# A change to a kernel

A Trainium2 kernel in raw Bass. Each change is traced through the code before it is run; then its result is given, and at the end why.

## The inputs

From the reference program:

~~~python
kernel_name = 'mk_recurrent_d1_jaxref_r8_6f15f0'
~~~

The reference program's inputs, by name, type and shape:

~~~text
L0_attn_x: float32 [2, 1024, 256]
L0_attn_Wq: float32 [2048, 256]
L0_attn_Wk: float32 [512, 256]
L0_attn_Wv: float32 [512, 256]
L0_attn_Wo: float32 [256, 2048]
L0_attn_qn_w: float32 [128]
L0_attn_kn_w: float32 [128]
L0_ffn_in_gamma: float32 [256]
L0_ffn_in_beta: float32 [256]
L0_ffn_agg_w: float32 [256, 256]
L0_ffn_agg_b: float32 [256]
L0_ffn_pn_gamma: float32 [256]
L0_ffn_pn_beta: float32 [256]
L0_ffn_d1_w: float32 [256, 1024]
L0_ffn_d1_b: float32 [1024]
L0_ffn_d2_w: float32 [1024, 256]
L0_ffn_d2_b: float32 [256]
L0_ffn_bc_w: float32 [256, 256]
L0_ffn_bc_b: float32 [256]
L0_ffn_gate_w: float32 [256, 256]
L0_ffn_gate_b: float32 [256]
L0_ffn_out_gamma: float32 [256]
L0_ffn_out_beta: float32 [256]
~~~

## The kernel

This version passes the check below. Parts that the changes do not touch are left out, as marked.

~~~python
import concourse.bass as bass
from concourse import mybir
from contextlib import ExitStack
F32 = mybir.dt.float32
F32R = mybir.dt.float32r
BF16 = mybir.dt.bfloat16
ALU = mybir.AluOpType
ACT = mybir.ActivationFunctionType
AX = mybir.AxisListType
BATCH, T, D = 2, 1024, 256
HEADS, KV, DH = 16, 4, 128
G = HEADS // KV
WINDOW = 64
HID, K_STEPS = 1024, 4
TILES = BATCH * T // 128
STEPS = TILES * KV
DC = D // 128
HC = HID // 128
REP = 64
TPB = T // 128
PAIRS = TILES // 2
EPS_X, EPS_N, EPS_R = 1e-5, 1e-6, 1e-6
Q_P, Q_K, Q_V, Q_G, JOBS = (0, 2, 4, 6), 1, 3, 5, 7
def build(nc, x, wq, wk, wv, wo, gw, aggw, d1w, d2w, bcw, cols, bcrow, rows128, gbrow, rope, masks, ident, out):
    ctx = ExitStack()
    with ctx:
        def sb(name, shape, dt=F32):
            return ctx.enter_context(nc.sbuf_tensor(name, shape, dt))
        def pb(name, shape=(128, 512)):
            return ctx.enter_context(nc.psum_tensor(name, list(shape), F32))
        def sem(name):
            return ctx.enter_context(nc.semaphore(name))
# ... lines 33 to 38 left out
        gb_sel = sb("gb_sel", [128, 128], F32R)
        store = sb("store", [128, 4 * 1024])
        t1 = [store[:, 512 * k:512 * k + 512] for k in (0, 1)]
        t2 = [store[:, 512 * k:512 * k + 512] for k in (2, 3)]
        qT = [store[:, 512 * k:512 * k + 512] for k in (4, 5)]
        prob = [store[:, 512 * k:512 * k + 512] for k in (6, 7)]
        cosq, sinq, cosk, sink = (sb(f"rope{k}", [128, TPB, DH]) for k in range(4))
        bc128 = sb("bc128", [128, 2 * D + 2 * DH])
        out_gamma, out_beta = bc128[:, 0:D], bc128[:, D:2 * D]
        maskt = [sb(f"mask{k}", [128, 2, 128], BF16) for k in (0, 1)]
        identf = sb("identf", [128, 128])
        neghalf, eps_x, eps_n, eps_r = (sb(n, [128, 4]) for n in ("neghalf", "eps_x", "eps_n", "eps_r"))
        hb = sb("hb", [128, BATCH, D])
        d1_s = sb("d1_s", [128, DC, HID])
        d2_s = sb("d2_s", [128, HC, D])
        colv = sb("colv", [128, HC + 8 * DC])
        mean_w = sb("mean_w", [128, 128])
        f_cent, f_sq, f_sc, f_t, th, thb = (sb(n, [128, DC, 2]) for n in ("f_cent", "f_sq", "f_sc", "f_t", "th", "thb"))
# ... lines 57 to 75 left out
        kt1, kt2 = kt[:, 0:512], kt[:, 512:1024]
# ... lines 77 to 88 left out
        grs = sb("grs", [128, 1])
        junk = sb("junk", [128, 512], BF16)
        ss = [sb(f"ss{k}", [128, G]) for k in (0, 1)]
        sse = [sb(f"sse{k}", [128, G]) for k in (0, 1)]
        rq = [sb(f"rq{k}", [128, G]) for k in (0, 1)]
        r2 = [sb(f"r2{k}", [128, 2, 2]) for k in (0, 1)]
        mx = [sb(f"mx{k}", [128, 4]) for k in (0, 1)]
        nb = [sb(f"nb{k}", [128, 4]) for k in (0, 1)]
        rsum = [sb(f"rsum{k}", [128, 4]) for k in (0, 1)]
        rinv = [sb(f"rinv{k}", [128, 4]) for k in (0, 1)]
        pT = [sb(f"pT{k}", [128, 2, 2, 2, 128], F32R) for k in (0, 1)]
        cT = [sb(f"cT{k}", [128, 2, G, 2, 64], F32R) for k in (0, 1)]
        PA = [pb("pa0"), pb("pa1")]
        TR = [pb("tr0"), pb("tr1")]
        SC = [pb("sc0"), pb("sc1")]
        CT = pb("ct")
        OU = pb("ou")
        F_MEAN, F_VAR = OU[:, 0:2], OU[:, 2:4]
        f_out = [bank[:, :].rearrange("p (m r b) -> p m r b", r=REP, b=2) for bank in (OU, CT)]
        F_TH = f_out[0][:, 0:DC, 0, :]
        d1_b = colv[:, 0:HC]
        in_gamma, in_beta, pn_gamma, pn_beta, agg_b, d2_b = (
            colv[:, HC + DC * k:HC + DC * k + DC].unsqueeze(2).to_broadcast([128, DC, 2]) for k in range(6))
        x_last = colv[:, HC + 6 * DC:HC + 8 * DC].rearrange("p (c b) -> p c b", b=2)
        l_mask = [sem("l_mask0"), sem("l_mask1")]
        l_b128, l_gb, l_ident, l_cols, l_agg, l_d1, l_d2, l_bc, l_bcb = (
            sem(n) for n in ("l_b128", "l_gb", "l_ident", "l_cols", "l_agg", "l_d1", "l_d2", "l_bc", "l_bcb"))
        l_x = [sem("l_x0"), sem("l_x1")]
        l_xr = [sem("l_xr0"), sem("l_xr1")]
        l_vlow = [sem("l_vlow0"), sem("l_vlow1")]
        l_vup = [sem("l_vup0"), sem("l_vup1")]
        st_out = [sem("st_out0"), sem("st_out1")]
        a_whi, d_wlo, p_init, d_tab, d_one = (sem(n) for n in ("a_whi", "d_wlo", "p_init", "d_tab", "d_one"))
        f_dve, f_act, f_pe, f_pool = sem("f_dve"), sem("f_act"), sem("f_pe"), sem("f_pool")
        f_link, f_ve, f_gam, f_thb = sem("f_link"), sem("f_ve"), sem("f_gam"), sem("f_thb")
        pe_xT, pe_pa, pe_T, pe_kT, pe_S, pe_X, pe_C, pe_O = (
            sem(n) for n in ("pe_xT", "pe_pa", "pe_T", "pe_kT", "pe_S", "pe_X", "pe_C", "pe_O"))
        a_xhi, a_qT, a_ssq, a_kss, a_vhi, a_kT, a_pt, a_exp, a_ct, a_gate, a_silu = (
            sem(n) for n in ("a_xhi", "a_qT", "a_ssq", "a_kss", "a_vhi", "a_kT", "a_pt", "a_exp", "a_ct",
                             "a_gate", "a_silu"))
        d_lst, d_lmv, d_xn, d_xlo, d_rope, d_krope, d_kadd, d_vlo, d_r2, d_mx, d_nb, d_pt, d_ct, d_rinv = (
            sem(n) for n in ("d_lst", "d_lmv", "d_xn", "d_xlo", "d_rope", "d_krope", "d_kadd", "d_vlo", "d_r2", "d_mx",
                             "d_nb", "d_pt", "d_ct", "d_rinv"))
        d_gu, d_gst, d_gmv, d_g1, d_g2, d_gg, d_out = (
            sem(n) for n in ("d_gu", "d_gst", "d_gmv", "d_g1", "d_g2", "d_gg", "d_out"))
        p_lve, p_lrs, p_add, p_sse, p_r, p_norm, p_kve, p_kr, p_k, p_gy, p_gve, p_grs, p_fin = (
            sem(n) for n in ("p_lve", "p_lrs", "p_add", "p_sse", "p_r", "p_norm", "p_kve", "p_kr",
                             "p_k", "p_gy", "p_gve", "p_grs", "p_fin"))
        quarter = [store[:, 1024 * k:1024 * k + 1024] for k in range(4)]
        after_d = [w[:, :, :].rearrange("p a b -> p (a b)")[:, 1024 * k:1024 * k + 1024] for w in (d1_s, d2_s) for k in (0, 1)]
        def wq_parts(g):
            return wq[:, g], Wq[:, 0, g], Wq[:, 1, g]
        chunks = [(*wq_parts(0), quarter[0]), (wk, Wk[:, 0], Wk[:, 1], quarter[1]),
# ... lines 142 to 146 left out
        W_Q, W_K, W_V, W_G, W_O = (0, 3, 4, 6), 1, 2, 5, (7, 8, 9, 10)
        NW = len(chunks)
        l_w = [sem(f"l_w{k}") for k in range(NW)]
        l_cos, l_sin = sem("l_cos"), sem("l_sin")
        def staged(k):
            src, hi, _, place = chunks[k]
            return place[:, 0:hi.shape[1] * hi.shape[2]].rearrange("p (a b) -> p a b", b=hi.shape[2])
        block = ctx.enter_context(nc.Block())
        def exists(s, lag=0):
            return not isinstance(s, int) or 0 <= s - lag < STEPS
        def tile_exists(n):
            return not isinstance(n, int) or 0 <= n < TILES
        def later(n, least=1):
            return not isinstance(n, int) or n >= least
        def wait(eng, s, n):
            if later(n):
                eng.wait_ge(s, n)
        def program(engine, slot):
            for k in range(8):
                slot(0, k, k)
            with engine.Fori(1, PAIRS - 1) as i:
                for k in range(8):
                    slot(i, k, 8 * i + k)
            for k in range(8 + 8):
                slot(PAIRS - 1 + k // 8, k % 8, 8 * (PAIRS - 1) + k)
        @block.sync
        def _(sp):
            sp.dma_start(colv[:, :], cols).then_inc(l_cols, 16)
            sp.dma_start(xt[0][:, :], x[0, 0:128, :]).then_inc(l_x[0], 16)
            sp.dma_start(identf[:, :], ident).then_inc(l_ident, 16)
            sp.dma_start(agg_s[:, :, :], aggw).then_inc(l_agg, 16)
            def load_w(k):
                sp.dma_start(staged(k), chunks[k][0]).then_inc(l_w[k], 16)
            load_w(0)
            load_w(1)
            sp.dma_start(d1_s[:, :, :], d1w).then_inc(l_d1, 16)
            sp.dma_start(bc128[:, :], rows128.partition_broadcast(128)).then_inc(l_b128, 16)
            for k, sem_r in ((0, l_cos), (1, l_sin)):
                sp.dma_start(quarter[2 + k].rearrange("p (m d) -> p m d", d=DH), rope[:, k, :, :]).then_inc(sem_r, 16)
            sp.dma_start(gbr[0:1, :], gbrow).then_inc(l_gb, 16)
            sp.dma_start(gbr[32:33, :], gbrow).then_inc(l_gb, 16)
            load_w(2)
            sp.dma_start(d2_s[:, :, :], d2w).then_inc(l_d2, 16)
            sp.wait_ge(d_wlo, 1)
            load_w(3)
            sp.wait_ge(d_wlo, 2)
            load_w(4)
            sp.dma_start(xt[1][:, :], x[0, 128:256, :]).then_inc(l_x[1], 16)
            for k in (0, 1):
                sp.dma_start(maskt[k][:, :, :], masks[:, k, :, :]).then_inc(l_mask[k], 16)
            sp.dma_start(bc_s[:, :, :], bcw).then_inc(l_bc, 16)
            sp.dma_start(bcb, bcrow.partition_broadcast(128)).then_inc(l_bcb, 16)
            sp.wait_ge(d_tab, 1)
            load_w(5)
            load_w(6)
            def slot(i, k, s):
                par, j, n = k // 4, k % 4, 2 * i + k // 4
                own = isinstance(i, int)
                if j == 0 and tile_exists(n) and (not own or n + 2 < TILES):
                    sp.wait_ge(d_xn, n + 1)
                    nxt = n + 2
                    sp.dma_start(xt[par][:, :], x.rearrange("b t d -> (b t) d")[bass.ds(nxt * 128, 128), :])\
                        .then_inc(l_x[par], 16)
                if j == 2 and tile_exists(n):
                    sp.wait_ge(d_vlo, n + 1)
                    wait(sp, pe_C, 4 * n - 4)
                    sp.dma_start(Vb[par][0:64, :, :].bitcast(F32), Va[par][0:64, :, :].bitcast(F32)).then_inc(l_vlow[par], 16)
                if j == 3 and tile_exists(n):
                    wait(sp, pe_C, 4 * n)
                    sp.wait_ge(d_vlo, n + 1)
                    sp.dma_start(Vb[1 - par][64:128, :, :].bitcast(F32), Va[par][64:128, :, :].bitcast(F32)).then_inc(l_vup[par], 16)
                if j == 3 and (not own or n >= 2):
                    sp.wait_ge(p_fin, n - 1)
                    prev = n - 2
                    sp.dma_start(out.rearrange("b t d -> (b t) d")[bass.ds(prev * 128, 128), :], xr[par][:, :])\
                        .then_inc(st_out[par], 16)
                if j == 3 and tile_exists(n):
                    if later(n, 2):
                        sp.wait_ge(st_out[par], 16 * i)
                    sp.dma_start(xr[par][:, :], x.rearrange("b t d -> (b t) d")[bass.ds(n * 128, 128), :])\
                        .then_inc(l_xr[par], 16)
                if k == 6 and (not own or i < PAIRS - 1):
                    sp.wait_ge(d_mx, 8 * i + 4)
                    sp.dma_start(maskt[0][:, :, :], masks[:, bass.ds((i + 1) % (TPB // 2), 1), :, :]
                                 .rearrange("p e u n -> p (e u) n")).then_inc(l_mask[0], 16)
                if own and s == 3:
                    sp.wait_ge(f_pe, 8 + 4 * (K_STEPS - 1))
                    load_w(W_O[0])
                    load_w(W_O[1])
                    sp.wait_ge(f_pe, 9 + 4 * (K_STEPS - 1))
                    load_w(W_O[2])
                    load_w(W_O[3])
            program(nc.sync, slot)
            for par in (0, 1):
                sp.wait_ge(l_vup[par], 16 * PAIRS)
                sp.wait_ge(st_out[par], 16 * PAIRS)
        @block.tensor
        def _(pe):
            def f_mean(dst, src, ready):
                pe.wait_ge(f_dve, ready)
                for c in range(DC):
                    last = nc.tensor.matmul(dst, mean_w[:, :], src[:, c, :], start=(c == 0), stop=(c == DC - 1))
                last.then_inc(f_pe, 1)
            def f_product(w, src, n_in, n_out):
                for m in range(n_out):
                    for c in range(n_in):
                        last = nc.tensor.matmul(f_out[m // 4][:, m % 4], w[:, c, 128 * m:128 * m + 128],
                                                src[:, c, :].unsqueeze(1).to_broadcast([128, REP, 2]),
                                                start=(c == 0), stop=(c == n_in - 1))
                last.then_inc(f_pe, 1)
            def step_mean(k):
                f_mean(F_MEAN, th, 5 + 4 * k)
            def step_var(k):
                f_mean(F_VAR, f_sq, 6 + 4 * k)
            def step_d1(k):
                pe.wait_ge(l_d1, 16)
                pe.wait_ge(f_dve, 7 + 4 * k)
                f_product(d1_s, f_t, DC, HC)
            def step_d2(k):
                pe.wait_ge(l_d2, 16)
                pe.wait_ge(f_act, k + 1)
                f_product(d2_s, hT, HC, DC)
            def broadcast_rows():
                pe.wait_ge(l_bc, 16)
                pe.wait_ge(f_dve, 6 + 4 * K_STEPS)
                for b in range(BATCH):
                    for c in range(DC):
                        last = nc.tensor.matmul(OU[:, D * b:D * b + D], thB[:, b, c, :], bc_s[:, c, :],
                                                start=(c == 0), stop=(c == DC - 1))
                last.then_inc(f_pe, 1)
            def x_turn(n, par):
                pe.wait_ge(d_xn, n + 1)
                for c in range(DC):
                    last = nc.tensor.transpose(TR[1][:, 128 * c:128 * c + 128], xn[par][:, 128 * c:128 * c + 128],
                                               identf[:, :])
                last.then_inc(pe_xT, 1)
            def product(dst, par, w, start):
                for c in range(DC):
                    for p, q in ((0, 0), (0, 1), (1, 0)):
                        last = nc.tensor.matmul(dst, xT[par][:, p, c, :], w[:, q, c, :],
                                                start=(start and c == 0 and p + q == 0),
                                                stop=(c == DC - 1 and p == 1))
                last.then_inc(pe_pa, 1)
            pe.wait_ge(p_init, 5)
            pe.wait_ge(l_cols, 16)
            for c in range(DC):
                last = nc.tensor.matmul(F_MEAN, mean_w[:, :], x_last[:, c, :], start=(c == 0), stop=(c == DC - 1))
# ... lines 294 to 296 left out
            f_mean(F_VAR, f_sq, 3)
            pe.wait_ge(l_agg, 16)
            pe.wait_ge(f_dve, 4)
            f_product(agg_s, f_t, DC, DC)
            pe.wait_ge(l_ident, 16)
            x_turn(0, 0)
            def slot(i, k, s):
# ... lines 304 to 307 left out
                if exists(s, 2):
                    t = s - 2
                    pe.wait_ge(p_add, t + 1)
                    if j == 0:
                        wait(pe, d_pt, t - 1)
# ... lines 313 to 321 left out
                if exists(s, 4):
# ... lines 323 to 325 left out
                    it = i if k >= 4 else i - 1
                    pe.wait_ge(l_vlow[pt], 16 * (it + 1))
                    wait(pe, l_vup[1 - pt], 16 * (it + pt))
                    wait(pe, d_ct, t)
                    for u in range(2):
                        V = (Vb, Va)[u][pt]
# ... lines 332 to 339 left out
                if j == 2 and tile_exists(n):
                    pe.wait_ge(p_k, n + 1)
                    wait(pe, d_pt, 4 * n - 1)
                    for h in range(KV):
# ... lines 344 to 366 left out
                if exists(s, 2):
                    t = s - 2
                    jt, pt = (k - 2) % 4, ((k - 2) // 4) % 2
                    nt = n if j >= 2 else n - 1
                    it = i if k >= 2 else i - 1
                    pe.wait_ge(a_qT, t + 1)
                    pe.wait_ge(a_kT, nt + 1)
                    wait(pe, a_exp, t - 1)
                    bank = SC[k % 2]
                    keys = kTb[pt][:, jt, :].rearrange("p (a c) -> p a c", c=64)
                    for p in range(2):
                        for u in range(2):
                            at = 128 * (2 * p + u)
                            kk = keys[:, 0:2, :] if u else keys[:, 0:3:2, :]
                            last = nc.tensor.matmul(bank[:, at:at + 128].rearrange("p (a c) -> p a c", a=2),
                                                    qT[k % 2][:, at:at + 128], kk, start=True, stop=True)
                    last.then_inc(pe_S, 1)
                if exists(s, 3):
                    t = s - 3
                    pe.wait_ge(p_norm, t + 1)
                    if j == 0 and tile_exists(n):
                        pe.wait_ge(d_xlo, n + 1)
# ... lines 389 to 411 left out
                if tile_exists(n):
# ... lines 413 to 419 left out
                            pe.wait_ge(d_wlo, W_V + 1)
                        pe.wait_ge(a_kss, n + 1)
                        product(PA[(par + Q_V) % 2][:, :], par, Wv, True)
                    if j == 2:
                        if first:
                            pe.wait_ge(d_wlo, W_G + 1)
                            pe.wait_ge(d_one, 1)
                        pe.wait_ge(d_vlo, n + 1)
                        dst = PA[(par + Q_G) % 2][:, 0:D]
                        nc.tensor.matmul(dst, gb_sel[:, :], gb_part[:, :], start=True, stop=False)
                        product(dst, par, Wg, False)
                if j == 3 and tile_exists(n + 1):
                    pe.wait_ge(a_qT, 4 * n + 2)
# ... lines 433 to 437 left out
        def _(act):
            def w_hi(k):
                act.wait_ge(l_w[k], 16)
                nc.scalar.activation(chunks[k][1], staged(k), ACT.Identity).then_inc(a_whi, 1)
            def x_hi(n, par):
                nc.scalar.activation(xT[par][:, 0, :, :], TR[1][:, 0:D].rearrange("p (c t) -> p c t", c=DC),
                                     ACT.Identity).then_inc(a_xhi, 1)
            def gelu(k):
                act.wait_ge(f_dve, 8 + 4 * k)
                nc.scalar.activation(hT[:, :, :], zz[:, :, :], ACT.Gelu).then_inc(f_act, 1)
            w_hi(0)
            w_hi(1)
            def slot(i, k, s):
# ... lines 451 to 459 left out
                if exists(s, 2):
                    t = s - 2
                    act.wait_ge(pe_T, t + 1)
                    wait(act, pe_S, t - 1)
                    nc.scalar.activation(qT[k % 2], TR[1 if j == 3 else 0][:, :], ACT.Identity).then_inc(a_qT, 1)
                if j == 2 and tile_exists(n):
                    act.wait_ge(pe_kT, n + 1)
# ... lines 467 to 478 left out
                if exists(s, 1):
                    t = s - 1
                    jt, pt = (k - 1) % 4, ((k - 1) // 4) % 2
                    act.wait_ge(d_rope, t + 1)
                    wait(act, p_sse, t - 1)
                    wait(act, a_ssq, t)
                    for h in range(G):
# ... lines 486 to 489 left out
                if j == 1 and tile_exists(n):
                    act.wait_ge(d_krope, n + 1)
                    wait(act, p_kve, n)
                    wait(act, a_kss, n)
                    for h in range(KV):
# ... lines 495 to 504 left out
                if j == 3 and tile_exists(n):
                    act.wait_ge(pe_pa, JOBS * n + Q_G + 1)
                    wait(act, d_gu, n)
                    nc.scalar.activation(gth[:, :], PA[(par + Q_G) % 2][:, 0:D], ACT.Tanh, scale=0.5).then_inc(a_gate, 1)
                if exists(s, 3):
                    t = s - 3
# ... lines 511 to 515 left out
                if exists(s, 2):
                    t = s - 2
                    act.wait_ge(d_nb, t + 1)
                    wait(act, pe_X, t - 1)
                    for c in range(4):
                        last = nc.scalar.activation(prob[k % 2][:, 128 * c:128 * c + 128],
                                                    SC[k % 2][:, 128 * c:128 * c + 128], ACT.Exp,
                                                    bias=nb[k % 2][:, c:c + 1], scale=r2[k % 2][:, c // 2, c % 2:c % 2 + 1],
                                                    accum_out=rsum[k % 2][:, c:c + 1])
                    last.then_inc(a_exp, 1)
                if j == 3 and tile_exists(n - 1):
                    act.wait_ge(d_g2, n)
                    wait(act, d_gg, n - 1)
                    nc.scalar.activation(gsl[:, :], gz[:, :], ACT.Tanh, scale=0.5).then_inc(a_silu, 1)
                if net:
                    gelu(k)
# ... lines 532 to 536 left out
        def _(pool):
            def rsqrt(dst, tmp, src, eps, s_tmp, n_tmp, s_dst):
                p, w = tmp.shape[0], tmp.shape[-1]
                nc.gpsimd.tensor_tensor(tmp, src, eps[0:p, 0:w], ALU.add).then_inc(s_tmp, 1)
                pool.wait_ge(s_tmp, n_tmp)
                nc.gpsimd.tensor_tensor(dst, tmp, neghalf[0:p, 0:w], ALU.pow).then_inc(s_dst, 1)
            nc.gpsimd.memset(eps_x[:, :], EPS_X)
            nc.gpsimd.memset(eps_n[:, :], EPS_N)
            nc.gpsimd.memset(eps_r[:, :], DH * EPS_R)
            nc.gpsimd.memset(neghalf[:, :], -0.5).then_inc(p_init, 1)
            nc.gpsimd.memset(kTb[0][:, :, 128:192], 0.0).then_inc(p_init, 1)
            nc.gpsimd.memset(Vb[0][:, :, :].bitcast(F32), 0.0).then_inc(p_init, 1)
            nc.gpsimd.memset(gb_part[:, :].bitcast(F32), 0.0).then_inc(p_init, 1)
            nc.gpsimd.memset(gb_sel[:, :].bitcast(F32), 0.0)
            nc.gpsimd.memset(mean_w[:, :], 1.0 / D).then_inc(p_init, 1)
            pool.wait_ge(p_init, 5)
            pool.wait_ge(d_lmv, 1)
            rsqrt(lrs[:, :], lve[:, :], lmv[:, 1:2], eps_x, p_lve, 1, p_lrs)
            def f_root(m):
                pool.wait_ge(f_ve, m + 1)
                nc.gpsimd.tensor_tensor(frs[:, :], fve[:, :], neghalf[:, 0:2], ALU.pow).then_inc(f_pool, 1)
            for m in range(3):
                f_root(m)
            def slot(i, k, s):
                par, j, n = k // 4, k % 4, 2 * i + k // 4
                if exists(s, 3):
                    t = s - 3
                    pool.wait_ge(d_rinv, t + 1)
                    p3 = prob[(k - 3) % 2].rearrange("p (c n) -> p c n", c=4)
                    nc.gpsimd.tensor_tensor(p3, p3, rinv[(k - 3) % 2][:, :].unsqueeze(2).to_broadcast([128, 4, 128]),
                                            ALU.mult).then_inc(p_norm, 1)
                if isinstance(s, int) and s in (1, 2):
                    f_root(2 + s)
                if exists(s, 1):
                    t = s - 1
                    q = (k - 1) % 2
                    pool.wait_ge(d_rope, t + 1)
                    nc.gpsimd.tensor_tensor(t1[q], t1[q], t2[q], ALU.add).then_inc(p_add, 1)
                    pool.wait_ge(a_ssq, t + 1)
                    wait(pool, d_r2, t - 1)
                    rsqrt(rq[q][:, :], sse[q][:, :], ss[q][:, :], eps_r, p_sse, t + 1, p_r)
                if j == 0 and tile_exists(n - 1):
                    pool.wait_ge(d_gu, n)
                    wait(pool, d_g1, n - 1)
                    nc.gpsimd.tensor_tensor(gy[:, :], gu[:, :], xn[1 - par][:, :], ALU.add).then_inc(p_gy, 1)
                if j == 0 and tile_exists(n + 1):
                    pool.wait_ge(d_lmv, n + 2)
                    rsqrt(lrs[:, :], lve[:, :], lmv[:, 1:2], eps_x, p_lve, n + 2, p_lrs)
                if j == 1 and tile_exists(n):
                    pool.wait_ge(a_kss, n + 1)
                    rsqrt(kr2[:, :], kr[:, :], kss[:, :], eps_r, p_kve, n + 1, p_kr)
                    pool.wait_ge(d_kadd, n + 1)
                    pool.wait_ge(p_kr, n + 1)
                    k3 = kt1[:, :].rearrange("p (h d) -> p h d", h=KV)
                    nc.gpsimd.tensor_tensor(k3, k3, kr2[:, :].unsqueeze(2).to_broadcast([128, KV, DH]),
                                            ALU.mult).then_inc(p_k, 1)
                if j == 2 and tile_exists(n - 1):
                    pool.wait_ge(d_gmv, n)
                    rsqrt(grs[:, :], gve[:, :], gmv[:, 1:2], eps_n, p_gve, n, p_grs)
                if j == 3 and (not isinstance(n, int) or n >= 2):
                    pool.wait_ge(d_out, n - 1)
                    pool.wait_ge(l_xr[par], 16 * i)
                    nc.gpsimd.tensor_tensor(xr[par][:, :], so[:, :], xr[par][:, :], ALU.add).then_inc(p_fin, 1)
                if isinstance(s, int) and s == 3:
                    f_root(5)
            program(nc.gpsimd, slot)
        @block.vector
        def _(dve):
            chain = [0]
            def link(ins):
                chain[0] += 1
                ins.then_inc(f_link, 1)
                dve.wait_ge(f_link, chain[0])
            def w_lo(k):
                dve.wait_ge(a_whi, k + 1)
                _, hi, lo, _ = chunks[k]
                nc.vector.tensor_tensor(lo, staged(k), hi.bitcast(F32), ALU.subtract).then_inc(d_wlo, 1)
            def x_lo(n, par):
                dve.wait_ge(a_xhi, n + 1)
                nc.vector.tensor_tensor(xT[par][:, 1, :, :], TR[1][:, 0:D].rearrange("p (c t) -> p c t", c=DC),
                                        xT[par][:, 0, :, :].bitcast(F32), ALU.subtract).then_inc(d_xlo, 1)
            def x_stats(n, par):
                nc.vector.bn_stats(lst[:, :], xt[par][:, :]).then_inc(d_lst, 1)
                dve.wait_ge(l_x[0], 16)
                dve.wait_ge(d_lst, n)
                nc.vector.bn_aggr(lmv[:, :], lst[:, :]).then_inc(d_lmv, 1)
            def x_norm(n, par):
                dve.wait_ge(p_lrs, n + 1)
                dve.wait_ge(d_lmv, n + 1)
                nc.vector.tensor_scalar(xn[par][:, :], xt[par][:, :], lmv[:, 0:1], lrs[:, 0:1], ALU.subtract,
                                        ALU.mult).then_inc(d_xn, 1)
            def over_rows(v):
                return v.unsqueeze(1).to_broadcast([128, DC, 2])
            def f_center(src, n_pe):
                dve.wait_ge(f_pe, n_pe)
                link(nc.vector.tensor_tensor(f_cent[:, :, :], src, over_rows(F_MEAN), ALU.subtract))
                nc.vector.tensor_tensor(f_sq[:, :, :], f_cent[:, :, :], f_cent[:, :, :], ALU.mult).then_inc(f_dve, 1)
            def f_scale(dst, m, n_pe, gamma, beta, eps):
                dve.wait_ge(f_pe, n_pe)
                nc.vector.tensor_scalar(fve[:, :], F_VAR, eps, None, ALU.add).then_inc(f_ve, 1)
                if gamma is None:
                    dve.wait_ge(f_pool, m + 1)
                    nc.vector.tensor_tensor(dst[:, :, :], f_cent[:, :, :], over_rows(frs[:, :]), ALU.mult).then_inc(f_dve, 1)
                    return
                nc.vector.tensor_tensor(f_sc[:, :, :], f_cent[:, :, :], gamma, ALU.mult).then_inc(f_gam, 1)
                dve.wait_ge(f_pool, m + 1)
                dve.wait_ge(f_gam, m)
                link(nc.vector.tensor_tensor(f_sc[:, :, :], f_sc[:, :, :], over_rows(frs[:, :]), ALU.mult))
                nc.vector.tensor_tensor(dst[:, :, :], f_sc[:, :, :], beta, ALU.add).then_inc(f_dve, 1)
            def step_center(k):
                f_center(th[:, :, :], 6 + 4 * k)
                nc.vector.tensor_tensor(thb[:, :, :], th[:, :, :], d2_b, ALU.add).then_inc(f_thb, 1)
            def step_scale(k):
                f_scale(f_t, 2 + k, 7 + 4 * k, pn_gamma, pn_beta, EPS_N)
            def step_hidden(k):
                dve.wait_ge(f_pe, 8 + 4 * k)
                for half in (0, 1):
                    own_m = slice(HC // 2 * half, HC // 2 * half + HC // 2)
                    last = nc.vector.tensor_tensor(zz[:, own_m, :], f_out[half][:, :, 0, :],
                                                   d1_b[:, own_m].unsqueeze(2).to_broadcast([128, HC // 2, 2]), ALU.add)
                last.then_inc(f_dve, 1)
            def step_thought(k):
                dve.wait_ge(f_thb, k + 1)
                dve.wait_ge(f_pe, 9 + 4 * k)
                nc.vector.tensor_tensor(th[:, :, :], F_TH, thb[:, :, :],
                                        ALU.add).then_inc(f_dve, 1)
            def copy_thought():
                dve.wait_ge(f_dve, 5 + 4 * K_STEPS)
                nc.vector.tensor_copy(thB[:, :, :, :], th[:, :, :].rearrange("p c b -> p b c").unsqueeze(3)
                                      .to_broadcast([128, BATCH, DC, 128])).then_inc(f_dve, 1)
            def broadcast_half():
                dve.wait_ge(l_bcb, 16)
                link(nc.vector.tensor_scalar(bcb, bcb, 0.5, None, ALU.mult))
                dve.wait_ge(f_pe, 6 + 4 * K_STEPS)
                link(nc.vector.scalar_tensor_tensor(out=hb[:, :, :], in0=OU[:, :].rearrange("p (b d) -> p b d", b=BATCH),
                                                    scalar=0.5, in1=bcb.unsqueeze(1).to_broadcast([128, BATCH, D]),
                                                    op0=ALU.mult, op1=ALU.add))
            def gate_bias():
                dve.wait_ge(l_gb, 32)
                dve.wait_ge(p_init, 5)
                link(nc.vector.tensor_copy(gbh[32:33, :], gbr[32:33, :]))
                nc.vector.tensor_copy(gb_part[0:1, :], gbr[0:1, :])
                nc.vector.tensor_tensor(gb_part[32:33, :], gbr[32:33, :], gbh[32:33, :].bitcast(F32), ALU.subtract)
                nc.vector.memset(gb_sel[0:1, :].bitcast(F32), 1.0)
                nc.vector.memset(gb_sel[32:33, :].bitcast(F32), 1.0).then_inc(d_one, 1)
            w1 = bc128[:, 2 * D:2 * D + 2 * DH]
            def rope_weights():
                dve.wait_ge(l_b128, 16)
                nc.vector.tensor_scalar(w1[:, 0:DH], w1[:, 0:DH], 1.0, None, ALU.add)
                link(nc.vector.tensor_scalar(w1[:, DH:2 * DH], w1[:, DH:2 * DH], 1.0, DH ** 0.5, ALU.add, ALU.mult))
            def rope_table(part, q, loaded):
                dve.wait_ge(loaded, 16)
                w = w1[:, DH * q:DH * q + DH].rearrange("p (a d) -> p a d", a=2)
                if part:
                    w = w[:, ::-1, :]
                tab = ((cosq, cosk), (sinq, sink))[part][q]
                raw = quarter[2 + part].rearrange("p (m a d) -> p m a d", a=2, d=DH // 2)
                return nc.vector.tensor_tensor(tab[:, :, :].rearrange("p m (a d) -> p m a d", a=2), raw,
                                               w.unsqueeze(1).to_broadcast([128, TPB, 2, DH // 2]), ALU.mult)
            dve.wait_ge(l_cols, 16)
            f_center(x_last, 1)
            dve.wait_ge(l_x[0], 16)
            link(nc.vector.bn_stats(lst[:, :], xt[0][:, :]))
            nc.vector.bn_aggr(lmv[:, :], lst[:, :]).then_inc(d_lmv, 1)
            f_scale(th, 0, 2, None, None, EPS_X)
            x_norm(0, 0)
            f_center(th[:, :, :], 3)
            f_scale(f_t, 1, 4, in_gamma, in_beta, EPS_N)
            w_lo(0)
            dve.wait_ge(f_pe, 5)
            nc.vector.tensor_tensor(th[:, :, :], F_TH, agg_b, ALU.add).then_inc(f_dve, 1)
            def rotate(dst_c, dst_s, bank, cos, sin, m):
                c = cos[:, bass.ds(m, 1), :].to_broadcast([128, 4, DH])
                q = sin[:, bass.ds(m, 1), :].rearrange("p m (a d) -> p m a d", a=2).to_broadcast([128, 4, 2, DH // 2])
                nc.vector.tensor_tensor(dst_c.rearrange("p (h d) -> p h d", h=4),
                                        bank.rearrange("p (h d) -> p h d", h=4), c, ALU.mult)
                return nc.vector.tensor_tensor(dst_s.rearrange("p (h a d) -> p h a d", h=4, a=2),
                                               bank.rearrange("p (h a d) -> p h a d", h=4, a=2)[:, :, ::-1, :], q,
                                               ALU.mult)
            def slot(i, k, s):
# ... lines 717 to 740 left out
                if exists(s, 3):
                    t = s - 3
                    dve.wait_ge(a_exp, t + 1)
                    wait(dve, p_norm, t - 1)
                    nc.vector.reciprocal(rinv[(k - 3) % 2][:, :], rsum[(k - 3) % 2][:, :]).then_inc(d_rinv, 1)
                if exists(s, 1):
                    t = s - 1
                    jt, pt = (k - 1) % 4, ((k - 1) // 4) % 2
                    it = i if k >= 1 else i - 1
                    nt = 2 * it + pt
                    dve.wait_ge(pe_pa, JOBS * nt + Q_P[jt] + 1)
                    wait(dve, pe_T, t - 1)
                    rotate(t1[(k - 1) % 2], t2[(k - 1) % 2], PA[(pt + Q_P[jt]) % 2][:, :], cosq, sinq,
                           (it % 4) * 2 + pt).then_inc(d_rope, 1)
                if first and k in (2, 3):
                    step_center(k)
                if first and k in (1, 2):
                    step_scale(k)
                if first and k == 4:
                    broadcast_half()
                if j == 0 and tile_exists(n - 1):
                    it = i if par else i - 1
                    dve.wait_ge(a_gate, n)
                    wait(dve, p_gy, n - 1)
                    nc.vector.scalar_tensor_tensor(out=gu[:, :], in0=gth[:, :], scalar=1.0,
                                                   in1=hb[:, bass.ds(it // 4, 1), :].rearrange("p b d -> p (b d)"),
                                                   op0=ALU.add, op1=ALU.mult).then_inc(d_gu, 1)
                if j == 1 and tile_exists(n):
                    dve.wait_ge(pe_pa, JOBS * n + Q_K + 1)
                    wait(dve, pe_kT, n)
                    rotate(kt1[:, :], kt2[:, :], PA[(par + Q_K) % 2][:, :], cosk, sink, (i % 4) * 2 + par)\
                        .then_inc(d_krope, 1)
                if first and k >= 4:
                    w_lo(W_O[k - 4])
# ... lines 775 to 777 left out
                    nc.vector.tensor_tensor(cT[k % 2][:, 1].rearrange("p h u t -> p u h t"),
                                            CT[:, :].rearrange("p (u h t) -> p u h t", u=2, h=G),
                                            cT[k % 2][:, 0].rearrange("p h u t -> p u h t").bitcast(F32),
                                            ALU.subtract).then_inc(d_ct, 1)
                if exists(s, 2):
                    t = s - 2
                    dve.wait_ge(p_r, t + 1)
                    wait(dve, a_exp, t - 1)
                    for u, hh in ((0, 0), (0, 1), (1, 0), (1, 1)):
                        if u and hh:
                            if first and k == 2:
                                dve.wait_ge(l_mask[1], 16)
                            if k == 2:
                                dve.wait_ge(l_mask[0], 16 * (i + 1))
                            dve.wait_ge(pe_S, t + 1)
                        last = nc.vector.tensor_copy(r2[k % 2][64 * hh:64 * hh + 64, :, u],
                                                     rq[k % 2][64 * u:64 * u + 64, hh::2])
                    last.then_inc(d_r2, 1)
                    for c in range(4):
                        block = SC[k % 2][:, 128 * c:128 * c + 128]
                        last = nc.vector.tensor_tensor_reduce(out=block, in0=block, in1=maskt[((k - 2) // 4) % 2][:, c % 2, :],
                                                              scale=1.0, scalar=-3e38, op0=ALU.add, op1=ALU.max,
                                                              accum_out=mx[k % 2][:, c:c + 1])
                    last.then_inc(d_mx, 1)
                if j == 1 and tile_exists(n):
                    dve.wait_ge(d_krope, n + 1)
                    nc.vector.tensor_tensor(kt1[:, :], kt1[:, :], kt2[:, :], ALU.add).then_inc(d_kadd, 1)
                if j == 2 and tile_exists(n):
                    dve.wait_ge(a_vhi, n + 1)
                    nc.vector.tensor_tensor(Va[par][:, 1, :], PA[(par + Q_V) % 2][:, :], Va[par][:, 0, :].bitcast(F32),
                                            ALU.subtract).then_inc(d_vlo, 1)
                if exists(s, 2):
                    t = s - 2
                    dve.wait_ge(d_mx, t + 1)
                    dve.wait_ge(d_r2, t + 1)
                    nc.vector.scalar_tensor_tensor(out=nb[k % 2][:, :], in0=mx[k % 2][:, :], scalar=-1.0,
                                                   in1=r2[k % 2][:, :, :].rearrange("p a u -> p (a u)"),
                                                   op0=ALU.mult, op1=ALU.mult).then_inc(d_nb, 1)
                if exists(s, 3):
                    t = s - 3
                    dve.wait_ge(a_pt, t + 1)
                    nc.vector.tensor_tensor(pT[(k - 3) % 2][:, 1],
                                            TR[0 if j >= 2 else 1][:, :].rearrange("p (a u c) -> p a u c", a=2, u=2),
                                            pT[(k - 3) % 2][:, 0].bitcast(F32), ALU.subtract).then_inc(d_pt, 1)
# ... lines 822 to 825 left out
                if j == 0 and (not isinstance(n, int) or (2 <= n < TILES + 2)):
                    dve.wait_ge(a_silu, n - 1)
                    wait(dve, d_out, n - 2)
                    nc.vector.scalar_tensor_tensor(out=gg[:, :], in0=gsl[:, :], scalar=1.0, in1=gz[:, :],
                                                   op0=ALU.add, op1=ALU.mult).then_inc(d_gg, 1)
                    dve.wait_ge(pe_O, 4 * n - 4)
                    dve.wait_ge(d_gg, n - 1)
                    wait(dve, p_fin, n - 2)
                    nc.vector.scalar_tensor_tensor(out=so[:, :], in0=OU[:, 0:D], scalar=0.5,
                                                   in1=gg[:, :], op0=ALU.mult, op1=ALU.mult).then_inc(d_out, 1)
                if j == 0 and tile_exists(n + 1):
                    dve.wait_ge(l_x[1 - par], 16 * (i + 1 + par))
                    dve.wait_ge(d_xn, n + 1)
                    x_stats(n + 1, 1 - par)
                if j == 1 and tile_exists(n - 1):
                    dve.wait_ge(p_gy, n)
                    wait(dve, d_g2, n - 1)
                    nc.vector.bn_stats(gst[:, :], gy[:, :]).then_inc(d_gst, 1)
# ... lines 844 to 846 left out
                if j == 2 and tile_exists(n + 1):
                    if later(n, 1):
                        dve.wait_ge(p_gy, n)
                    x_norm(n + 1, 1 - par)
                if j == 3 and tile_exists(n - 1):
                    dve.wait_ge(p_grs, n)
                    dve.wait_ge(d_gmv, n)
                    wait(dve, d_gg, n - 1)
                    nc.vector.scalar_tensor_tensor(out=gz[:, :], in0=gy[:, :], scalar=gmv[:, 0:1], in1=out_gamma,
                                                   op0=ALU.subtract, op1=ALU.mult).then_inc(d_g1, 1)
                    dve.wait_ge(d_g1, n)
                    nc.vector.scalar_tensor_tensor(out=gz[:, :], in0=gz[:, :], scalar=grs[:, 0:1], in1=out_beta,
                                                   op0=ALU.mult, op1=ALU.add).then_inc(d_g2, 1)
                if net and k > 0:
                    step_thought(k)
# ... lines 862 to 864 left out
def kernel(**inputs):
# ... lines 866 to 870 left out
    def parts(w, c=DC):
        return np.ascontiguousarray(w.reshape(c, 128, -1).transpose(1, 0, 2))
    def col(v):
        return v.reshape(-1, 128).T
# ... lines 875 to 895 left out
    rope = np.stack([np.concatenate([cos, cos], 1), np.concatenate([-sin, sin], 1)])
    arrays["rope"] = np.ascontiguousarray(rope.reshape(2, TPB, 128, DH).transpose(2, 0, 1, 3).astype(np.float32))
    tok, key = np.arange(128)[:, None] % 64, np.arange(128)[None, :]
    second = (key >= tok) & (key <= tok + WINDOW)
    before = (key >= 64) & (key >= tok + 64)
    same = (key < 64) & (key <= tok)
    inside = np.stack([same | before, second])
    masks = np.stack([np.stack([same, second])] + [inside] * (TPB // 2 - 1))
    arrays["masks"] = np.ascontiguousarray(
        np.where(masks, 0.0, -1e30).transpose(2, 0, 1, 3).astype(ml_dtypes.bfloat16))
    arrays["ident"] = np.eye(128, dtype=np.float32)
    nc = bacc.Bacc("TRN2", target_bir_lowering=False, num_devices=1)
    aps = {k: nc.dram_tensor(k, v.shape, mybir.dt.from_np(v.dtype), kind="ExternalInput").ap()
           for k, v in arrays.items()}
    out = nc.dram_tensor("out", (BATCH, T, D), F32, kind="ExternalOutput").ap()
# ... lines 911 to 913 left out
~~~

## The check

Each version is built for the chip and then run in the instruction-level simulator with its race detector on. The run must end, and the outputs must be finite and agree with the reference within bounds. A version can fail by a data race, a semaphore race, a deadlock, NaN or inf, wrong values, a read of memory that it has not written, or a refusal by the build. The simulator fills memory that was never written with NaN and refuses most reads of bytes that still belong to an earlier tile.

## Change 1, to the kernel above

~~~diff
--- before.py
+++ after.py
@@ -45,8 +45,9 @@
         cosq, sinq, cosk, sink = (sb(f"rope{k}", [128, TPB, DH]) for k in range(4))
         bc128 = sb("bc128", [128, 2 * D + 2 * DH])
         out_gamma, out_beta = bc128[:, 0:D], bc128[:, D:2 * D]
-        maskt = [sb(f"mask{k}", [128, 2, 128], BF16) for k in (0, 1)]
+        maskt = sb("maskt", [128, 4, 2, 128], BF16)
         identf = sb("identf", [128, 128])
+        identb = sb("identb", [128, 128], BF16)
         neghalf, eps_x, eps_n, eps_r = (sb(n, [128, 4]) for n in ("neghalf", "eps_x", "eps_n", "eps_r"))
         hb = sb("hb", [128, BATCH, D])
         d1_s = sb("d1_s", [128, DC, HID])
@@ -92,7 +93,7 @@
         sse = [sb(f"sse{k}", [128, G]) for k in (0, 1)]
         rq = [sb(f"rq{k}", [128, G]) for k in (0, 1)]
         r2 = [sb(f"r2{k}", [128, 2, 2]) for k in (0, 1)]
-        mx = [sb(f"mx{k}", [128, 4]) for k in (0, 1)]
+        nmx = [sb(f"nmx{k}", [128, 4]) for k in (0, 1)]
         nb = [sb(f"nb{k}", [128, 4]) for k in (0, 1)]
         rsum = [sb(f"rsum{k}", [128, 4]) for k in (0, 1)]
         rinv = [sb(f"rinv{k}", [128, 4]) for k in (0, 1)]
@@ -110,9 +111,8 @@
         in_gamma, in_beta, pn_gamma, pn_beta, agg_b, d2_b = (
             colv[:, HC + DC * k:HC + DC * k + DC].unsqueeze(2).to_broadcast([128, DC, 2]) for k in range(6))
         x_last = colv[:, HC + 6 * DC:HC + 8 * DC].rearrange("p (c b) -> p c b", b=2)
-        l_mask = [sem("l_mask0"), sem("l_mask1")]
-        l_b128, l_gb, l_ident, l_cols, l_agg, l_d1, l_d2, l_bc, l_bcb = (
-            sem(n) for n in ("l_b128", "l_gb", "l_ident", "l_cols", "l_agg", "l_d1", "l_d2", "l_bc", "l_bcb"))
+        l_b128, l_gb, l_mask, l_ident, l_cols, l_agg, l_d1, l_d2, l_bc, l_bcb = (
+            sem(n) for n in ("l_b128", "l_gb", "l_mask", "l_ident", "l_cols", "l_agg", "l_d1", "l_d2", "l_bc", "l_bcb"))
         l_x = [sem("l_x0"), sem("l_x1")]
         l_xr = [sem("l_xr0"), sem("l_xr1")]
         l_vlow = [sem("l_vlow0"), sem("l_vlow1")]
@@ -192,8 +192,7 @@
             sp.wait_ge(d_wlo, 2)
             load_w(4)
             sp.dma_start(xt[1][:, :], x[0, 128:256, :]).then_inc(l_x[1], 16)
-            for k in (0, 1):
-                sp.dma_start(maskt[k][:, :, :], masks[:, k, :, :]).then_inc(l_mask[k], 16)
+            sp.dma_start(maskt[:, 0:2, :, :], masks).then_inc(l_mask, 16)
             sp.dma_start(bc_s[:, :, :], bcw).then_inc(l_bc, 16)
             sp.dma_start(bcb, bcrow.partition_broadcast(128)).then_inc(l_bcb, 16)
             sp.wait_ge(d_tab, 1)
@@ -225,10 +224,6 @@
                         sp.wait_ge(st_out[par], 16 * i)
                     sp.dma_start(xr[par][:, :], x.rearrange("b t d -> (b t) d")[bass.ds(n * 128, 128), :])\
                         .then_inc(l_xr[par], 16)
-                if k == 6 and (not own or i < PAIRS - 1):
-                    sp.wait_ge(d_mx, 8 * i + 4)
-                    sp.dma_start(maskt[0][:, :, :], masks[:, bass.ds((i + 1) % (TPB // 2), 1), :, :]
-                                 .rearrange("p e u n -> p (e u) n")).then_inc(l_mask[0], 16)
                 if own and s == 3:
                     sp.wait_ge(f_pe, 8 + 4 * (K_STEPS - 1))
                     load_w(W_O[0])
@@ -372,14 +367,25 @@
                     pe.wait_ge(a_qT, t + 1)
                     pe.wait_ge(a_kT, nt + 1)
                     wait(pe, a_exp, t - 1)
+                    if first:
+                        pe.wait_ge(p_init, 6)
+                        pe.wait_ge(d_one, 4)
+                        pe.wait_ge(l_mask, 16)
                     bank = SC[k % 2]
+                    if pt == 0:
+                        mk = maskt[:, bass.ds(it % 4, 1), :, :]
+                    else:
+                        mk = maskt[:, 1:2, :, :]
+                    nc.tensor.matmul(bank[:, :].rearrange("p (a u c) -> p a u c", a=2, u=2), identb[:, :],
+                                     mk.to_broadcast([128, 2, 2, 128]), start=True, stop=False)
                     keys = kTb[pt][:, jt, :].rearrange("p (a c) -> p a c", c=64)
                     for p in range(2):
                         for u in range(2):
                             at = 128 * (2 * p + u)
                             kk = keys[:, 0:2, :] if u else keys[:, 0:3:2, :]
                             last = nc.tensor.matmul(bank[:, at:at + 128].rearrange("p (a c) -> p a c", a=2),
-                                                    qT[k % 2][:, at:at + 128], kk, start=True, stop=True)
+                                                    qT[k % 2][:, at:at + 128], kk, start=False,
+                                                    stop=(p == 1 and u == 1))
                     last.then_inc(pe_S, 1)
                 if exists(s, 3):
                     t = s - 3
@@ -423,7 +429,7 @@
                     if j == 2:
                         if first:
                             pe.wait_ge(d_wlo, W_G + 1)
-                            pe.wait_ge(d_one, 1)
+                            pe.wait_ge(d_one, 4)
                         pe.wait_ge(d_vlo, n + 1)
                         dst = PA[(par + Q_G) % 2][:, 0:D]
                         nc.tensor.matmul(dst, gb_sel[:, :], gb_part[:, :], start=True, stop=False)
@@ -557,6 +563,9 @@
                 nc.gpsimd.tensor_tensor(frs[:, :], fve[:, :], neghalf[:, 0:2], ALU.pow).then_inc(f_pool, 1)
             for m in range(3):
                 f_root(m)
+            pool.wait_ge(l_mask, 16)
+            nc.gpsimd.tensor_copy(maskt[:, 2:4, :, :], maskt[:, 1:2, :, :].to_broadcast([128, 2, 2, 128]))\
+                .then_inc(p_init, 1)
             def slot(i, k, s):
                 par, j, n = k // 4, k % 4, 2 * i + k // 4
                 if exists(s, 3):
@@ -678,7 +687,7 @@
                 nc.vector.tensor_copy(gb_part[0:1, :], gbr[0:1, :])
                 nc.vector.tensor_tensor(gb_part[32:33, :], gbr[32:33, :], gbh[32:33, :].bitcast(F32), ALU.subtract)
                 nc.vector.memset(gb_sel[0:1, :].bitcast(F32), 1.0)
-                nc.vector.memset(gb_sel[32:33, :].bitcast(F32), 1.0).then_inc(d_one, 1)
+                nc.vector.memset(gb_sel[32:33, :].bitcast(F32), 1.0).then_inc(d_one, 3)
             w1 = bc128[:, 2 * D:2 * D + 2 * DH]
             def rope_weights():
                 dve.wait_ge(l_b128, 16)
@@ -702,6 +711,8 @@
             x_norm(0, 0)
             f_center(th[:, :, :], 3)
             f_scale(f_t, 1, 4, in_gamma, in_beta, EPS_N)
+            dve.wait_ge(l_ident, 16)
+            nc.vector.tensor_copy(identb[:, :], identf[:, :]).then_inc(d_one, 1)
             w_lo(0)
             dve.wait_ge(f_pe, 5)
             nc.vector.tensor_tensor(th[:, :, :], F_TH, agg_b, ALU.add).then_inc(f_dve, 1)
@@ -752,6 +763,15 @@
                     wait(dve, pe_T, t - 1)
                     rotate(t1[(k - 1) % 2], t2[(k - 1) % 2], PA[(pt + Q_P[jt]) % 2][:, :], cosq, sinq,
                            (it % 4) * 2 + pt).then_inc(d_rope, 1)
+                if exists(s, 2):
+                    t = s - 2
+                    dve.wait_ge(p_r, t + 1)
+                    wait(dve, a_exp, t - 1)
+                    for hh in range(2):
+                        for u in range(2):
+                            last = nc.vector.tensor_copy(r2[k % 2][64 * hh:64 * hh + 64, :, u],
+                                                         rq[k % 2][64 * u:64 * u + 64, hh::2])
+                    last.then_inc(d_r2, 1)
                 if first and k in (2, 3):
                     step_center(k)
                 if first and k in (1, 2):
@@ -781,27 +801,10 @@
                                             ALU.subtract).then_inc(d_ct, 1)
                 if exists(s, 2):
                     t = s - 2
-                    dve.wait_ge(p_r, t + 1)
+                    dve.wait_ge(pe_S, t + 1)
                     wait(dve, a_exp, t - 1)
-                    for u, hh in ((0, 0), (0, 1), (1, 0), (1, 1)):
-                        if u and hh:
-                            if first and k == 2:
-                                dve.wait_ge(l_mask[1], 16)
-                            if k == 2:
-                                dve.wait_ge(l_mask[0], 16 * (i + 1))
-                            dve.wait_ge(pe_S, t + 1)
-                        last = nc.vector.tensor_copy(r2[k % 2][64 * hh:64 * hh + 64, :, u],
-                                                     rq[k % 2][64 * u:64 * u + 64, hh::2])
-                    last.then_inc(d_r2, 1)
-                    for c in range(4):
-                        block = SC[k % 2][:, 128 * c:128 * c + 128]
-                        last = nc.vector.tensor_tensor_reduce(out=block, in0=block, in1=maskt[((k - 2) // 4) % 2][:, c % 2, :],
-                                                              scale=1.0, scalar=-3e38, op0=ALU.add, op1=ALU.max,
-                                                              accum_out=mx[k % 2][:, c:c + 1])
-                    last.then_inc(d_mx, 1)
-                if j == 1 and tile_exists(n):
-                    dve.wait_ge(d_krope, n + 1)
-                    nc.vector.tensor_tensor(kt1[:, :], kt1[:, :], kt2[:, :], ALU.add).then_inc(d_kadd, 1)
+                    nc.vector.tensor_reduce(nmx[k % 2][:, :], SC[k % 2][:, :].rearrange("p (c n) -> p c n", c=4), AX.X,
+                                            ALU.max, negate=True).then_inc(d_mx, 1)
                 if j == 2 and tile_exists(n):
                     dve.wait_ge(a_vhi, n + 1)
                     nc.vector.tensor_tensor(Va[par][:, 1, :], PA[(par + Q_V) % 2][:, :], Va[par][:, 0, :].bitcast(F32),
@@ -810,9 +813,11 @@
                     t = s - 2
                     dve.wait_ge(d_mx, t + 1)
                     dve.wait_ge(d_r2, t + 1)
-                    nc.vector.scalar_tensor_tensor(out=nb[k % 2][:, :], in0=mx[k % 2][:, :], scalar=-1.0,
-                                                   in1=r2[k % 2][:, :, :].rearrange("p a u -> p (a u)"),
-                                                   op0=ALU.mult, op1=ALU.mult).then_inc(d_nb, 1)
+                    nc.vector.tensor_tensor(nb[k % 2][:, :], nmx[k % 2][:, :],
+                                            r2[k % 2][:, :, :].rearrange("p a u -> p (a u)"), ALU.mult).then_inc(d_nb, 1)
+                if j == 1 and tile_exists(n):
+                    dve.wait_ge(d_krope, n + 1)
+                    nc.vector.tensor_tensor(kt1[:, :], kt1[:, :], kt2[:, :], ALU.add).then_inc(d_kadd, 1)
                 if exists(s, 3):
                     t = s - 3
                     dve.wait_ge(a_pt, t + 1)
@@ -899,8 +904,7 @@
     second = (key >= tok) & (key <= tok + WINDOW)
     before = (key >= 64) & (key >= tok + 64)
     same = (key < 64) & (key <= tok)
-    inside = np.stack([same | before, second])
-    masks = np.stack([np.stack([same, second])] + [inside] * (TPB // 2 - 1))
+    masks = np.stack([np.stack([same, second]), np.stack([same | before, second])])
     arrays["masks"] = np.ascontiguousarray(
         np.where(masks, 0.0, -1e30).transpose(2, 0, 1, 3).astype(ml_dtypes.bfloat16))
     arrays["ident"] = np.eye(128, dtype=np.float32)
~~~

### Trace

1. The diff, hunk by hunk.
- `maskt` becomes one tile [128, 4, 2, 128] BF16, and `identb` [128, 128] BF16 is new.
- `mx` becomes `nmx`.
- The `l_mask` pair becomes one semaphore.
- SP loads `maskt[:, 0:2]` once, and the reload at `k == 6` goes.
- PE starts each SC bank with an `identb` x mask matmul, and the four score matmuls use `start=False`.
- The gate job waits `d_one` 4.
- Pool copies mask entry 1 into entries 2 and 3 and makes the sixth `p_init` increment.
- `gate_bias` adds 3 to `d_one`. A DVE copy into `identb` adds 1.
- The r2 copies move earlier in the DVE slot. `tensor_reduce` with negate replaces the four masked reductions. `nb` becomes a plain product, and the kt1 add moves after it.
- The host stacks two mask entries, not four.

2. Mask shapes and indices. The host array is (2, 2, 128, 128), and `transpose(2, 0, 1, 3)` makes it [tok, e, u, key], which matches `maskt[:, 0:2, :, :]`. Entry 0 is [same, second] and entry 1 is the inside pair. Pool writes entries 2 and 3 from entry 1, so all four entries have a writer. For pt 0 the index is `it % 4`. The old reload used `(i + 1) % (TPB // 2)` with TPB // 2 = 4, so i = 0, 1, 4, 7 give 0, 1, 0, 3 in both versions. For pt 1 entry 1 is used, as the old `maskt[1]` held `masks[:, 1]`. At k = 0, 1 the step belongs to pt 1, so `it = i - 1` does not touch the index there. Values agree.

3. Does the mask land on the right scores? The matmul computes identb.T @ mask, with the token on partitions. Output columns are `(a u c)` with a the broadcast dim, hence column 128 * (2a + u) + c. Scores use `at = 128 * (2 * p + u)`, and the old code used `c % 2` for u. These match. Products of 0 and -1e30 are zeros, so nothing non-finite appears, and a masked score is about -1e30.

4. Accumulation bits. The mask matmul has `start=True` and writes all 512 fp32 columns of one bank on 128 partitions, exactly the one-bank limit. The Trainium skill's PSUM page states that first_mm clears the bank's bits, the write then sets its columns, and a later matmul without first_mm adds where the bit is set. The four score matmuls touch disjoint columns, all with bits set, so each adds. Blocks 0 to 2 never carry `stop=True`. The same page says last_mm behaves as 0, and only the last matmul increments `pe_S`. The operands of the mask matmul are both BF16, and output is F32 PSUM. Mixing with the score matmuls' dtype occurs only in the PSUM sum.

5. SC bank sharing. PE at step t waits `a_exp` t - 1, meaning exp of t - 2 is done on that bank. That exp waited `d_nb`, which waited `d_mx`, so the DVE read is done too. DVE now waits `pe_S` t + 1 before `tensor_reduce`, and ACT reads after `d_nb` t + 1. Engines take the bank in turn. Exp now reads masked scores straight from PE, since DVE no longer writes them back.

6. Can Pool block on `l_mask` before its slots? It waits after f_root 0 to 2. SP issues the mask load right after `load_w(4)` and xt[1], behind `d_wlo` 2. DVE's `x_stats` for tile 1 in slot 0 waits `l_x[1]`, whose DMA precedes the mask DMA with no wait between. Pool's old next wait, `d_lmv` 2, needed that same xt[1]. The load therefore needs nothing from Pool's slots, and Pool passes.

7. Semaphore counts. `p_init`: five increments before, all on Pool, then the sixth; waits for 5 are met before the sixth exists, and PE's 6 needs all. `d_one`: 1 from the `identb` copy and 3 from the last memset, total 4; both waits ask for 4, so neither increment alone can meet them. The skill's overview names an increment of 1 for compute semaphores; the language's `then_inc` takes a count, and the total is what decides here. Could `p_init` 6 be reached without the DMA? No: Pool waits `l_mask` 16 first.

8. Does PE's earlier `d_one` 4 wait make a cycle? In slot 2 PE now waits before the scores, and DVE in slot 2 waits `pe_S` 1 at the reduction. The call of `gate_bias` is in unseen lines. The old gate job waited `d_one` in the same PE slot, j == 2, after the scores. A cycle would need `gate_bias` to stand after the DVE reduction of slot 2. Printed lines show no such call, so this stays a residual risk. The `identb` copy runs in the DVE prelude after `l_ident` 16, which SP issues third without a wait.

9. Moved r2 copies. DVE slot s waits `p_r` s - 1, made in Pool slot s - 1. At s = 2, Pool slot 1 needs `f_root(3)`, i.e. `step_scale(1)` of DVE slot 1, then `d_rope` 1 and `a_ssq` 1. At s = 3, Pool slot 2 needs `f_root(4)`, from `step_scale(2)` of DVE slot 2. Both lie in earlier DVE slots. At a middle trip the Pool waits `d_rinv` and `d_rope` also belong to DVE slot s - 1. Nothing jumped over (gate product, rope of K, `d_ct`) feeds that `p_r`. Overwriting `r2[k % 2]` is guarded by `a_exp` t - 1, and Pool's rewrite of rq by `d_r2` t - 1.

10. Reduction. Input is PSUM viewed as [128, 4, 128], one PSUM tensor input; output is SBUF [128, 4] over AX.X. With negate the output is -max, so `nb = nmx * r2` equals the old -1 * mx * r2. The product waits both `d_mx` t + 1 and `d_r2` t + 1, which covers the same-engine read-after-write the skill's VectorE page warns of. `nmx` reuse two steps on is covered by `a_exp`, through `d_nb`.

11. The kt1 add. It still waits `d_krope` n + 1 and now follows the reduction for t = s - 2. At j == 1 the scores of that step need `a_kT` of tile n - 1 only, so no loop through `d_kadd` n + 1 arises. Pool's `p_k` and PE's K transpose at j == 2 follow.

12. Removed waits. SP's `d_mx` wait guarded the mask reload, which is gone. The mask is written once, and PE orders itself behind `l_mask` 16 and `p_init` 6 in `first`. SBUF grows by 1,280 bytes per partition; the total cannot be formed from the lines shown.

13. Forecast. No fault was found. The riskiest new access is the mask matmul over a whole SC bank, closed by `wait(pe, a_exp, t - 1)` and the bits it sets for the adds that follow. Behind it is the unseen place of `gate_bias`, a possible hang only. A pass is expected.

Verdict before the run: it passes the check (chance of passing: 82 in 100).

### Result

The version passed the check.

## Why change 1 passed

A near version failed with a data race:

~~~text
RaceCondition: Serialization hazard (Pool instruction with Q7 core 4 writing SBUF partitions 64-79 then Pool instruction with Q7 core 0 writing SBUF partitions 64-79): the earlier instruction is Pool instruction #31 and engine Pool is only synchronized with Pool instructions through #29 when the current instruction issues; two Q7 cores both reading, or both writing, the same 16 SBUF partitions at the same time can corrupt data and hang the Pool engine (seen on trn2 hardware). Make the Pool engine wait for the earlier instruction's completion before it issues the current one.
Earlier instruction:
[cut]
~~~

From that version to this one (the hunks that bear on the fault; 15 others are left out):

~~~diff
--- before.py
+++ after.py
@@ -21,5 +21,4 @@
 PAIRS = TILES // 2
 EPS_X, EPS_N, EPS_R = 1e-5, 1e-6, 1e-6
-SPREAD = ((0, 0), (0, 1), (1, 0), (1, 1))
 Q_P, Q_K, Q_V, Q_G, JOBS = (0, 2, 4, 6), 1, 3, 5, 7
 def build(nc, x, wq, wk, wv, wo, gw, aggw, d1w, d2w, bcw, cols, bcrow, rows128, gbrow, rope, masks, ident, out):
@@ -576,16 +582,6 @@
                     pool.wait_ge(d_rope, t + 1)
                     nc.gpsimd.tensor_tensor(t1[q], t1[q], t2[q], ALU.add).then_inc(p_add, 1)
-                if exists(s, 2):
-                    wait(pool, a_exp, s - 3)
-                    pool.wait_ge(p_r, s - 1)
-                    for u, hh in SPREAD[:3]:
-                        last = nc.gpsimd.tensor_tensor(r2[k % 2][64 * hh:64 * hh + 64, :, u],
-                                                       rq[k % 2][64 * u:64 * u + 64, hh::2],
-                                                       ones[64 * u:64 * u + 64, 0:2], ALU.mult)
-                    last.then_inc(p_r2, 1)
-                if exists(s, 1):
                     pool.wait_ge(a_ssq, t + 1)
                     wait(pool, d_r2, t - 1)
-                    wait(pool, p_r2, t - 1)
                     rsqrt(rq[q][:, :], sse[q][:, :], ss[q][:, :], eps_r, p_sse, t + 1, p_r)
                 if j == 0 and tile_exists(n - 1):
@@ -766,4 +764,13 @@
                     rotate(t1[(k - 1) % 2], t2[(k - 1) % 2], PA[(pt + Q_P[jt]) % 2][:, :], cosq, sinq,
                            (it % 4) * 2 + pt).then_inc(d_rope, 1)
+                if exists(s, 2):
+                    t = s - 2
+                    dve.wait_ge(p_r, t + 1)
+                    wait(dve, a_exp, t - 1)
+                    for hh in range(2):
+                        for u in range(2):
+                            last = nc.vector.tensor_copy(r2[k % 2][64 * hh:64 * hh + 64, :, u],
+                                                         rq[k % 2][64 * u:64 * u + 64, hh::2])
+                    last.then_inc(d_r2, 1)
                 if first and k in (2, 3):
                     step_center(k)
@@ -795,25 +802,8 @@
                 if exists(s, 2):
                     t = s - 2
-                    dve.wait_ge(p_r, t + 1)
+                    dve.wait_ge(pe_S, t + 1)
                     wait(dve, a_exp, t - 1)
-                    for u, hh in SPREAD[3:]:
-                        if u and hh:
-                            if first and k == 2:
-                                dve.wait_ge(l_mask[1], 16)
-                            if k == 2:
-                                dve.wait_ge(l_mask[0], 16 * (i + 1))
-                            dve.wait_ge(pe_S, t + 1)
-                        last = nc.vector.tensor_copy(r2[k % 2][64 * hh:64 * hh + 64, :, u],
-                                                     rq[k % 2][64 * u:64 * u + 64, hh::2])
-                    last.then_inc(d_r2, 1)
-                    for c in range(4):
-                        block = SC[k % 2][:, 128 * c:128 * c + 128]
-                        last = nc.vector.tensor_tensor_reduce(out=block, in0=block, in1=maskt[((k - 2) // 4) % 2][:, c % 2, :],
-                                                              scale=1.0, scalar=-3e38, op0=ALU.add, op1=ALU.max,
-                                                              accum_out=mx[k % 2][:, c:c + 1])
-                    last.then_inc(d_mx, 1)
-                if j == 1 and tile_exists(n):
-                    dve.wait_ge(d_krope, n + 1)
-                    nc.vector.tensor_tensor(kt1[:, :], kt1[:, :], kt2[:, :], ALU.add).then_inc(d_kadd, 1)
+                    nc.vector.tensor_reduce(nmx[k % 2][:, :], SC[k % 2][:, :].rearrange("p (c n) -> p c n", c=4), AX.X,
+                                            ALU.max, negate=True).then_inc(d_mx, 1)
                 if j == 2 and tile_exists(n):
                     dve.wait_ge(a_vhi, n + 1)
~~~

The change rewrites the placement of the r2 spread, which moves rq rows between partition halves. It stays on the Vector engine: `nc.vector.tensor_copy(r2[k % 2][64 * hh:64 * hh + 64, :, u],` after `dve.wait_ge(p_r, t + 1)`. `a_exp` guards the overwrite, and `d_r2` holds Pool's next rewrite of rq.

The near version gave three of the four pieces to Pool: `for u, hh in SPREAD[:3]`. The deciding rule comes from the message: two Q7 cores must not both read, or both write, the same 16 partitions at once. Cores count from the operand's start partition. The piece (0, 1) writes `r2[...][64:128]`, so core 0 writes partitions 64-79. An earlier Pool write starting at partition 0 gives partitions 64-79 to core 4. That is likely the `t1[q]` add just before, since the piece (0, 0) writes partitions 0-63 only. `pool.wait_ge(p_r, s - 1)` covers the previous slot's rsqrt, not that add. The message reports synchronization only through #29 while the earlier instruction is #31.

The skill's GPSIMD page agrees that consecutive Pool instructions are no barrier between cores. In the passing version the printed Pool compute operands that are sliced by partition start at 0, so this shift does not arise.

The trace in hindsight. The forecast was right. Steps 4, 5 and 10 carry it: the whole-bank start matmul followed by `start=False` adds, the turns on the SC banks, and the waits on both `d_mx` and `d_r2`. Recounted: `d_one` 3 + 1 = 4, `p_init` 5 + 1 = 6, SBUF 1,024 + 256 = 1,280 bytes.

Step 9 checked the order of the r2 copies but did not ask what keeping them off Pool avoids, which is where the near version failed.

Step 8 rested on the left-out call of `gate_bias`, and said so; step 6 also leaned on the unprinted `w_lo(1)` behind `d_wlo` 2. The pass settles both for the simulator; a chip run is not run.

To carry over. When work that shifts data between partition halves moves to Pool, count the Q7 cores from each operand's start partition and check for a completion wait between Pool instructions whose different cores read, or write, the same 16 partitions.
